# A change to a kernel

A Trainium2 kernel in Tile for eight cores. Each change is traced through the code before it is run; then its result is given, and at the end why.

## The inputs

From the reference program:

~~~python
kernel_name = 'mk_xattn_ffn_d1_seqx_r4_acd5a2'
~~~

The reference program's inputs, by name, type and shape, before any split over the cores:

~~~text
x: bfloat16 [16, 256, 256]
ctx_1024: bfloat16 [16, 256, 256]
L0_xattn_Wq: bfloat16 [256, 256]
L0_xattn_Wk: bfloat16 [256, 256]
L0_xattn_Wv: bfloat16 [256, 256]
L0_xattn_Wo: bfloat16 [256, 256]
L0_ffn_gate_w: bfloat16 [2, 256]
L0_ffn_w1: bfloat16 [2, 256, 1024]
L0_ffn_b1: bfloat16 [2, 1024]
L0_ffn_w2: bfloat16 [2, 1024, 256]
L0_ffn_b2: bfloat16 [2, 256]
L0_ffn_sw1: bfloat16 [256, 1024]
L0_ffn_sb1: bfloat16 [1024]
L0_ffn_sw2: bfloat16 [1024, 256]
L0_ffn_sb2: bfloat16 [256]
~~~

## The kernel

This version passes the check below.

~~~python
from contextlib import ExitStack
from concourse import mybir
from concourse.masks import make_identity
BF = mybir.dt.bfloat16
F32 = mybir.dt.float32
I32 = mybir.dt.int32
ALU = mybir.AluOpType
ACTF = mybir.ActivationFunctionType
AX = mybir.AxisListType
ET = mybir.EngineType
H = 16
SAFE = 80.0**2 / 16.0
def input_shard_spec():
    c = ("core_a", "core_b", "hbm")
    return {"x": (c, None, None), "ctx_1024": (c, None, None)}
def kernel(tc, ins, outs):
    nc = tc.nc
    x, ctx, out = ins["x"], ins["ctx_1024"], outs[0]
    Wq, Wk, Wv, Wo = (ins["L0_xattn_W" + c] for c in "qkvo")
    V = nc.vector
    S = nc.scalar
    P = nc.gpsimd
    T = nc.tensor
    with (
        tc.sbuf_pool(name="const", bufs=1) as cp,
        tc.sbuf_pool(name="work", bufs=2) as wp,
        tc.sbuf_pool(name="pt", bufs=6) as ptp,
        tc.psum_pool(name="ps", bufs=2) as ps,
        ExitStack() as phase,
    ):
        pools = {}
        xs = cp.tile([128, 2, 2, 256], BF, name="xs")
        cs = cp.tile([128, 2, 2, 256], BF, name="cs")
        wn = [cp.tile([128, 2, 256], BF, name=f"wn{i}") for i in range(4)]
        def ld(eng, dst, src):
            eng.dma_start(out=dst, in_=src)
        def wld(eng, i, w):
            ld(eng, wn[i][:], w.rearrange("(k p) d -> p k d", p=128))
        def xld(b):
            ld(nc.sync, xs[:, b], x[b].rearrange("(p s) d -> p s d", s=2))
        def cld(b):
            ld(nc.sync, cs[:, b], ctx[b].rearrange("(k p) d -> p k d", k=2))
        wld(nc.sync, 1, Wq)
        wld(nc.scalar, 0, Wk)
        xld(0)
        cld(0)
        xld(1)
        wld(nc.sync, 2, Wv)
        cld(1)
        wld(nc.sync, 3, Wo)
        rows = cp.tile([28, 128], BF, name="rows")
        b2 = cp.tile([3, 256], BF, name="b2")
        ld(nc.sync, rows[0:16, :], ins["L0_ffn_b1"].rearrange("e (j p) -> (e j) p", p=128))
        ld(nc.sync, rows[16:24, :], ins["L0_ffn_sb1"].rearrange("(j p) -> j p", p=128))
        ld(nc.sync, rows[24:28, :], ins["L0_ffn_gate_w"].rearrange("e (k p) -> (e k) p", p=128))
        ld(nc.sync, b2[0:2, :], ins["L0_ffn_b2"][:, :])
        ld(nc.sync, b2[2:3, :], ins["L0_ffn_sb2"].rearrange("(o d) -> o d", o=1))
        w1 = [cp.tile([128, 2, 1024], BF, name=f"w1_{e}") for e in range(3)]
        w2 = [cp.tile([128, 8, 256], BF, name=f"w2_{e}") for e in range(3)]
        for e in (2, 1, 0):
            src = ins["L0_ffn_sw1"] if e == 2 else ins["L0_ffn_w1"][e]
            ld(nc.sync, w1[e][:], src.rearrange("(k p) h -> p k h", p=128))
        for e in (2, 1, 0):
            src = ins["L0_ffn_sw2"] if e == 2 else ins["L0_ffn_w2"][e]
            ld(nc.sync, w2[e][:], src.rearrange("(j p) d -> p j d", p=128))
        ident = cp.tile([128, 128], BF, name="ident")
        warm = cp.tile([128, 256], BF, name="warm")
        mhalf = cp.tile([128, 2], F32, name="mhalf")
        mult = cp.tile([128, 1], F32, name="mult")
        ones = cp.tile([3, 128], BF, name="ones")
        vbd = [cp.tile([128, 2, H, 34], BF, name=f"vbd{b}") for b in range(2)]
        meo = cp.tile([128, 2], F32, name="meo")
        hind = cp.tile([128, 8], BF, name="hind")
        dia3 = cp.tile([128, 128], BF, name="dia3")
        hindw = cp.tile([128, 2, 8], BF, name="hindw")
        ones128 = cp.tile([128, 1], BF, name="ones128")
        wT = [cp.tile([128, 2, 256], BF, name=f"wT{i}") for i in range(4)]
        x1 = [cp.tile([128, 2, 256], F32, name=f"x1_{b}") for b in range(2)]
        x1b = [cp.tile([128, 2, 256], F32, name=f"x1b_{b}") for b in range(2)]
        ys = [[cp.tile([128, 256], BF, name=f"ys{b}{s}") for s in range(2)] for b in range(2)]
        every = [[cp.tile([128, 8, 256], BF, name=f"every{b}{s}") for s in range(2)] for b in range(2)]
        qT = [[cp.tile([128, 2, 256], BF, name=f"qT{b}{e}") for e in range(2)] for b in range(2)]
        kT = [[cp.tile([128, 2, 256], BF, name=f"kT{b}{e}") for e in range(2)] for b in range(2)]
        cT = [cp.tile([128, 2, 256], BF, name=f"cT{b}") for b in range(2)]
        xT = [cp.tile([128, 2, 256], BF, name=f"xT{b}") for b in range(2)]
        hT = [cp.tile([128, 24, 256], BF, name=f"hT{b}") for b in range(2)]
        ac = [cp.tile([128, 2, 4, 256], BF, name=f"ac{b}") for b in range(2)]
        bias = cp.tile([128, 28], F32, name="bias")
        gd = cp.tile([128, 2], F32, name="gd")
        gw = cp.tile([128, 2, 128], BF, name="gw")
        b2bc = cp.tile([128, 256], F32, name="b2bc")
        def mm(dt=F32):
            return ps.tile([128, 512 if dt == F32 else 1024], dt, tag="mm", name="mm")
        def pvt(dt=F32):
            return pools["sp"].tile([128, 512 if dt == F32 else 1024], dt, tag="pv", name="pv")
        def sct(dt=F32):
            return pools["at"].tile([128, 2, 512 if dt == F32 else 1024], dt, tag="sc", name="sc")
        def acopy(out, in_):
            S.activation(out=out, in_=in_, func=ACTF.Copy)
        def vcopy(out, in_):
            V.tensor_copy(out=out, in_=in_)
        def two(t):
            return t.rearrange("p (k f) -> p k f", k=2)
        def weight_T(i, copy, pt):
            pt = two(pt[:, 0:512])
            for ik in range(2):
                for ok in range(2):
                    T.transpose(pt[:, ik, ok * 128 : ok * 128 + 128], wn[i][:, ok, ik * 128 : ik * 128 + 128], ident[:])
            copy(out=wT[i][:], in_=pt)
        def token_T(src, o, copy, pt):
            pt = two(pt[:, 0:512])
            for k in range(2):
                for s in range(2):
                    T.transpose(pt[:, k, s * 128 : s * 128 + 128], src[:, s, k * 128 : k * 128 + 128], ident[:])
            copy(out=o[:], in_=pt)
        def ln_sums(src):
            st = wp.tile([128, 2, 6], F32, name="st")
            for s in range(2):
                V.bn_stats(out=st[:, s], in_=src[:, s])
            return st
        def ln_rstd(st):
            mv = wp.tile([128, 2, 2], F32, name="mv")
            rs = wp.tile([128, 2], F32, name="rs")
            for s in range(2):
                V.bn_aggr(out=mv[:, s], in_=st[:, s])
            V.tensor_scalar(out=rs[:], in0=mv[:, :, 1], scalar1=1e-5, scalar2=None, op0=ALU.add)
            P.tensor_tensor(out=rs[:], in0=rs[:], in1=mhalf[:], op=ALU.pow)
            return mv, rs
        def ln_stats(src):
            return ln_rstd(ln_sums(src))
        def ln_apply(src, mv, rs):
            xn = wp.tile([128, 2, 256], BF, name="xn")
            for s in range(2):
                V.tensor_scalar(
                    out=xn[:, s], in0=src[:, s], scalar1=mv[:, s, 0:1], scalar2=rs[:, s : s + 1],
                    op0=ALU.subtract, op1=ALU.mult,
                )
            return xn
        def proj_T(p, w, src, ot):
            for k in range(2):
                T.matmul(p, lhsT=wT[w][:, k, ot * 128 : ot * 128 + 128], rhs=src[:, k], start=k == 0, stop=k == 1)
        def k_odd(b, p, ot):
            S.activation(out=kT[b][1][:, ot], in_=p, func=ACTF.Copy, scale=meo[:, 1:2])
        def k_even(b, p, ot):
            S.activation(out=kT[b][0][:, ot], in_=p, func=ACTF.Copy, scale=meo[:, 0:1])
        def key_bounds(b, squares, pn):
            for ot in range(2):
                for s in range(2):
                    for i, sq in enumerate(squares[ot]):
                        T.matmul(
                            pn[:, ot, s], lhsT=sq[:, s * 128 : s * 128 + 128], rhs=hindw[:, ot],
                            start=i == 0, stop=i == len(squares[ot]) - 1,
                        )
            bad = cp.tile([128, 32], BF, name=f"bad{b}")
            V.tensor_scalar(
                out=bad[:], in0=pn.rearrange("p o s h -> p (o s h)"), scalar1=SAFE, scalar2=None, op0=ALU.is_gt
            )
            return bad
        def count_unsafe(b, bad, pf):
            T.matmul(pf[0:1, 0:32], lhsT=ones128[:], rhs=bad[:], start=True, stop=True)
            count = cp.tile([1, 1], I32, name=f"count{b}")
            with nc.allow_low_precision("whole numbers up to 128"):
                V.tensor_reduce(out=count[:], in_=pf[0:1, 0:32], axis=AX.X, op=ALU.max)
            return count
        def load_count(count):
            return nc.values_load(
                count[0:1, 0:1], engines=[ET.PE, ET.DVE], min_val=0, max_val=128,
                skip_runtime_bounds_check_because="a count of 128 tokens",
            )
        def values(b, p, copy):
            for s in range(2):
                for k in range(2):
                    T.matmul(p[:, s], lhsT=cT[b][:, k, s * 128 : s * 128 + 128], rhs=wT[2][:, k], start=k == 0, stop=k == 1)
            vs = wp.tile([128, 2, 256], BF, name="vs")
            copy(out=vs[:], in_=p)
            for c in range(2):
                pr_ = slice(64 * c, 64 * c + 64)
                P.tensor_copy(
                    out=vbd[b][pr_, :, :, 17 * c : 17 * c + 16], in_=vs[pr_].rearrange("p s (h d) -> p s h d", d=16)
                )
        def unit(n):
            return n // 4, n // 2 % 2, n % 2
        def qk(n, qs, ks):
            ot, e, w = unit(n)
            sc = sct()
            for kt in range(2):
                for i in range(2):
                    r = slice(32 * (2 * w + i), 32 * (2 * w + i) + 32)
                    T.matmul(
                        sc[:, i, kt * 256 : kt * 256 + 256],
                        lhsT=ks[e][r, ot, kt * 128 : kt * 128 + 128], rhs=qs[e][r, ot], start=True, stop=True,
                    )
            return sc
        def ex(sc, p, scale):
            S.activation(out=p[:].rearrange("p i k q -> p i (k q)"), in_=sc[:], func=ACTF.Exp, scale=scale)
        def ptile():
            return ptp.tile([128, 2, 2, 256], BF, name="p")
        def pv(b, n, pts, between):
            ot, e, _ = unit(n)
            o = sct() if (b, n) == (1, 6) else pools["pv"].tile([128, 2, 512], F32, name="o")
            for w in range(2):
                for i in range(2):
                    for s in range(2):
                        for kt in range(2):
                            f = 34 * (4 * i + 2 * s + kt)
                            T.matmul(
                                o[:, w, f : f + 34], lhsT=pts[w][:, i, kt, s * 128 : s * 128 + 128],
                                rhs=vbd[b][:, kt, 8 * ot + 4 * w + 2 * i + e], start=True, stop=True,
                            )
            between()
            ov = o[:, :, 0:272].rearrange("p w (i m f) -> p w i m f", i=2, f=17)
            rr = wp.tile([128, 2, 2, 8], F32, name="rr")
            V.reciprocal(
                out=rr[:].rearrange("p w i m -> p w (i m)"), in_=o[:, :, 0:272].rearrange("p w (n f) -> p w n f", f=17)[:, :, :, 16]
            )
            V.tensor_tensor(
                out=ac[b][:, :, :, 128 * ot : 128 * ot + 128].rearrange("p s c (w i e d) -> p e w i (s c) d", w=2, i=2, e=2)[:, e],
                in0=ov[:, :, :, :, 0:16],
                in1=rr[:].rearrange("p w i (m o) -> p w i m o", o=1).to_broadcast([128, 2, 2, 8, 16]),
                op=ALU.mult,
            )
        def shift_by_max(b):
            ind = cp.tile([128, 256], BF, name=f"ind{b}")
            mng = cp.tile([128, 2, 128], BF, name=f"mng{b}")
            rowc = cp.tile([128, 4], F32, name=f"rowc{b}")
            idc = ident[:].rearrange("p (g u d) -> p g u d", g=4, u=2)
            iv = ind[:].rearrange("p (c q) -> p c q", c=4)
            for e in range(2):
                V.memset(ind[:], 0.0)
                for c in range(4):
                    V.tensor_reduce(out=rowc[:, c : c + 1], in_=idc[:, :, 1 - e, c], axis=AX.X, op=ALU.add)
                    V.tensor_scalar(out=iv[:, c], in0=iv[:, c], scalar1=rowc[:, c : c + 1], scalar2=None, op0=ALU.add)
                V.tensor_scalar(out=qT[b][e][:], in0=qT[b][e][:], scalar1=meo[:, e : e + 1], scalar2=None, op0=ALU.mult)
                for s in range(2):
                    for ot in range(2):
                        V.memset(mng[:, ot], 0.0)
                        for g in range(4):
                            r = slice(32 * g, 32 * g + 32)
                            pm = mm()
                            T.matmul(
                                pm[:, 0:256], lhsT=qT[b][e][r, ot, s * 128 : s * 128 + 128], rhs=kT[b][e][r, ot],
                                start=True, stop=True,
                            )
                            c0 = 32 * g + 16 * (1 - e)
                            V.tensor_reduce(
                                out=mng[:, ot, c0 : c0 + 4],
                                in_=pm[:, 0:256].rearrange("p (c q) -> p c q", c=4),
                                axis=AX.X, op=ALU.max, negate=True,
                            )
                    for ot in range(2):
                        pmt = mm(BF)
                        T.transpose(pmt[:, 0:128], mng[:, ot], ident[:])
                        qs = qT[b][e][:, ot, s * 128 : s * 128 + 128]
                        V.tensor_tensor(out=qs, in0=qs, in1=pmt[:, 0:128], op=ALU.add)
                for ot in range(2):
                    V.tensor_tensor(out=kT[b][e][:, ot], in0=kT[b][e][:, ot], in1=ind[:], op=ALU.add)
        def out_proj(b, aT, po):
            for s in range(2):
                for k in range(2):
                    T.matmul(po[:, s], lhsT=aT[:, k, s * 128 : s * 128 + 128], rhs=wT[3][:, k], start=k == 0, stop=False)
                T.matmul(po[:, s], lhsT=ident[:], rhs=xs[:, b, s], start=False, stop=True)
        def gate_split(xT):
            pg = mm()
            for k in range(2):
                T.matmul(pg[:, 0:256], lhsT=gw[:, k], rhs=xT[:, k], start=k == 0, stop=k == 1)
            xe = wp.tile([128, 2, 2, 256], BF, name="xe")
            for k in range(2):
                V.scalar_tensor_tensor(out=xe[:, 1, k], in0=pg[:, 0:256], scalar=0.0, in1=xT[:, k], op0=ALU.is_gt, op1=ALU.mult)
            P.tensor_tensor(out=xe[:, 0], in0=xT[:], in1=xe[:, 1], op=ALU.subtract)
            return [xe[:, 0], xe[:, 1], xT]
        JS = list(range(16, 24)) + list(range(8, 16)) + list(range(0, 8))
        def hidden(b, j, xx, ph, on_act):
            e = j // 8
            for k in range(2):
                T.matmul(ph, lhsT=w1[e][:, k, (j % 8) * 128 : (j % 8) * 128 + 128], rhs=xx[:, k], start=k == 0, stop=k == 1)
            if on_act:
                S.activation(out=hT[b][:, j], in_=ph, func=ACTF.Relu, bias=bias[:, j : j + 1])
            else:
                V.tensor_scalar(out=hT[b][:, j], in0=ph, scalar1=bias[:, j : j + 1], scalar2=0.0, op0=ALU.add, op1=ALU.max)
        def late():
            return pools["ff"].tile([128, 512], F32, tag="late", name="late", bufs=2)[:, 0:256]
        def early():
            return pools["ff"].tile([128, 512], F32, tag="early", name="early", bufs=4)[:, 0:256]
        def hidden_n(b, n, xx):
            j = JS[n]
            ph = late() if (b or n > 6) and n % 3 == 0 else early()
            hidden(b, j, xx[j // 8], ph, n % 3 != 2 if b == 0 else n % 2 == 0)
        def ffn_out(b, s):
            py = late()
            for n, j in enumerate(JS):
                T.matmul(py, lhsT=hT[b][:, j, s * 128 : s * 128 + 128], rhs=w2[j // 8][:, j % 8], start=n == 0, stop=n == 23)
            V.tensor_tensor(out=ys[b][s][:], in0=py, in1=x1b[b][:, s], op=ALU.add)
        def after(b):
            st = {}
            def a0():
                st["aT"] = wp.tile([128, 2, 256], BF, name="aT")
                half(0, vcopy if b == 0 else acopy)
            def half(ot, copy=vcopy):
                pa = mm()[:, 0:256]
                for s in range(2):
                    for c in range(4):
                        T.matmul(
                            pa[:, s * 128 : s * 128 + 128], lhsT=ac[b][:, s, c, ot * 128 : ot * 128 + 128],
                            rhs=(dia3 if c == 3 else ident)[:], start=c == 0, stop=c == 3,
                        )
                copy(out=st["aT"][:, ot], in_=pa)
            def a1():
                half(1)
            def a2():
                st["po"] = two(mm()[:])
                out_proj(b, st["aT"], st["po"])
                st["sums"] = ln_sums(st["po"])
            def a3():
                st["ln"] = ln_rstd(st["sums"])
            def a4():
                st["xn"] = ln_apply(st["po"], *st["ln"])
            def a4b():
                acopy(x1[b][:], st["po"])
                P.tensor_tensor(
                    out=x1b[b][:], in0=x1[b][:],
                    in1=b2bc[:].rearrange("p (o d) -> p o d", o=1).to_broadcast([128, 2, 256]), op=ALU.add,
                )
            def a5():
                st["x2T"] = wp.tile([128, 2, 256], BF, name="x2T")
                token_T(st["xn"], st["x2T"], vcopy if b == 0 else acopy, mm(BF)[:])
            def a6():
                st["xx"] = gate_split(st["x2T"])
            return st, [a0, a1, a2, a3, a4, a4b, a5, a6]
        ev = [e[:] for es in every for e in es]
        with (
            tc.collective(replica_groups=[list(range(8))], shared_outs=ev, sems=4) as cc,
            tc.manual_schedule(engines={ET.PE, ET.Activation, ET.DVE, ET.Pool}),
        ):
            pools["at"] = phase.enter_context(tc.psum_pool(name="at", bufs=2))
            start = phase.enter_context(ExitStack())
            pools["sp"] = start.enter_context(tc.psum_pool(name="sp", bufs=2))
            V.memset(warm[:], 0.0)
            make_identity(nc, ident[:])
            P.memset(mhalf[:], -0.5)
            wps = sct()
            def pad(n):
                for _ in range(n):
                    T.matmul(wps[:, 0, 0:256], lhsT=warm[:, 0:128], rhs=warm[:], start=True, stop=True)
            pad(11)
            for r in range(4):
                V.memset(mult[32 * r : 32 * r + 32, :], float(r + 1))
            V.memset(ones[:], 1.0)
            V.memset(ones128[:], 1.0)
            V.memset(vbd[0][:], 0.0)
            for b in range(2):
                if b == 1:
                    P.memset(vbd[1][:], 0.0)
                for c in range(2):
                    (V if b == 0 else P).memset(vbd[b][64 * c : 64 * c + 64, :, :, 17 * c + 16 : 17 * c + 17], 1.0)
            idv = ident[:].rearrange("p (g e d) -> p e g d", g=4, e=2)
            for e in range(2):
                V.tensor_reduce(out=meo[:, e : e + 1], in_=idv[:, e], axis=AX.XY, op=ALU.add)
            with nc.allow_low_precision("sums of zeros and one 1"):
                V.tensor_reduce(out=hind[:], in_=ident[:].rearrange("p (h d) -> p h d", d=16), axis=AX.X, op=ALU.add)
            ln0 = ln_stats(xs[:, 0])
            weight_T(1, acopy, mm(BF)[:])
            weight_T(0, acopy, mm(BF)[:])
            token_T(cs[:, 0], cT[0], vcopy, pvt(BF)[:])
            gr = two(pvt()[:, 0:256])
            for ot in range(2):
                for k in range(2):
                    w = wT[1][:, k, ot * 128 : ot * 128 + 128]
                    T.matmul(gr[:, ot], lhsT=w, rhs=w, start=k == 0, stop=k == 1)
            sums1 = ln_sums(xs[:, 1])
            gab = cp.tile([128, 2, 128], BF, name="gab")
            S.activation(out=gab[:], in_=gr, func=ACTF.Abs)
            pad(1)
            pk = [mm(), mm()]
            k2 = [wp.tile([128, 256], BF, name="k2") for _ in range(2)]
            for ot in range(2):
                proj_T(pk[ot][:, 0:256], 0, cT[0], ot)
                S.activation(out=k2[ot][:], in_=pk[ot][:, 0:256], func=ACTF.Square)
            ph = pvt()[:, 0:16].rearrange("p (o h) -> p o h", o=2)
            for ot in range(2):
                T.matmul(ph[:, ot], lhsT=gab[:, ot], rhs=hind[:], start=True, stop=True)
            xn = ln_apply(xs[:, 0], *ln0)
            k_odd(0, pk[0][:, 0:256], 0)
            k_even(0, pk[0][:, 0:256], 0)
            hb = hind[:].rearrange("p (o h) -> p o h", o=1).to_broadcast([128, 2, 8])
            V.tensor_tensor(out=hindw[:], in0=ph, in1=hb, op=ALU.mult)
            ln1 = ln_rstd(sums1)
            k_odd(0, pk[1][:, 0:256], 1)
            k_even(0, pk[1][:, 0:256], 1)
            pad(2)
            x0p = pvt(BF)[:]
            token_T(xn, xT[0], lambda out, in_: None, x0p)
            bad0 = key_bounds(0, [[k2[0][:]], [k2[1][:]]], pvt()[:, 0:32].rearrange("p (o s h) -> p o s h", o=2, s=2))
            V.tensor_copy(out=xT[0][:], in_=two(x0p[:, 0:512]))
            pad(2)
            count0 = count_unsafe(0, bad0, pvt())
            xn1 = ln_apply(xs[:, 1], *ln1)
            pad(1)
            pq = pvt()[:, 0:256]
            proj_T(pq, 1, xT[0], 0)
            acopy(qT[0][0][:, 0], pq)
            pq = pvt()[:, 0:256]
            proj_T(pq, 1, xT[0], 1)
            acopy(qT[0][0][:, 1], pq)
            for ot in range(2):
                P.tensor_copy(out=qT[0][1][:, ot], in_=qT[0][0][:, ot])
            pad(3)
            start.close()
            pools["pv"] = phase.enter_context(tc.psum_pool(name="pv", bufs=1, reuse_waits="tile"))
            unsafe = load_count(count0)
            with tc.If(unsafe > 0):
                shift_by_max(0)
            pend = {}
            st = {}
            def start_unit(b, n):
                pend[b, n] = ptile()
                ex(qk(n, qT[b], kT[b]), pend[b, n], 0.25)
            def finish_pair(b, k, between=lambda: None):
                pv(b, 2 * k, [pend[b, 2 * k + w] for w in range(2)], between)
            def f_v0():
                values(0, two(mm()[:]), vcopy)
            def f_wv():
                weight_T(2, vcopy, mm(BF)[:])
            def f_c1():
                token_T(cs[:, 1], cT[1], vcopy, mm(BF)[:])
            def f_k1():
                pk = two(mm()[:])
                for ot in range(2):
                    proj_T(pk[:, ot], 0, cT[1], ot)
                k1 = wp.tile([128, 2, 256], BF, name="k1")
                vcopy(k1[:], pk)
                st["sq"] = wp.tile([128, 2, 256], BF, name="k21")
                V.tensor_tensor(out=st["sq"][:], in0=k1[:], in1=k1[:], op=ALU.mult)
                for e in range(2):
                    V.tensor_scalar(out=kT[1][e][:], in0=k1[:], scalar1=meo[:, e : e + 1], scalar2=None, op0=ALU.mult)
            def f_x1():
                token_T(xn1, xT[1], vcopy, mm(BF)[:])
            def f_q1():
                pq = two(mm()[:])
                for ot in range(2):
                    proj_T(pq[:, ot], 1, xT[1], ot)
                st["pq"] = pq
            def f_q1e():
                V.tensor_copy(out=qT[1][0][:], in_=st["pq"])
                P.tensor_copy(out=qT[1][1][:], in_=qT[1][0][:])
            def f_v1():
                values(1, two(mm()[:]), vcopy)
            def f_const():
                m = pools["pv"].tile([128, 2, 512], F32, name="o")[:, 0]
                T.matmul(m[:, 0:28], lhsT=rows[:], rhs=ident[0:28, 0:28], start=True, stop=True)
                T.matmul(m[:, 256:512], lhsT=ones[:], rhs=b2[:], start=True, stop=True)
                V.tensor_copy(out=bias[:], in_=m[:, 0:28])
                V.tensor_copy(out=b2bc[:], in_=m[:, 256:512])
                V.tensor_tensor(out=gd[:], in0=bias[:, 26:28], in1=bias[:, 24:26], op=ALU.subtract)
                P.tensor_copy(out=gw[:], in_=gd[:].rearrange("p (k o) -> p k o", o=1).to_broadcast([128, 2, 128]))
            def f_norm():
                pn = mm()[:, 0:32].rearrange("p (o s h) -> p o s h", o=2, s=2)
                st["bad1"] = key_bounds(1, [[st["sq"][:, ot]] for ot in range(2)], pn)
            def f_wo():
                weight_T(3, vcopy, mm(BF)[:])
            def f_flag():
                st["count1"] = count_unsafe(1, st["bad1"], mm())
            def f_if():
                with tc.If(load_count(st["count1"]) > 0):
                    shift_by_max(1)
            s0, steps0 = after(0)
            s1, steps1 = after(1)
            P.tensor_scalar(out=dia3[:], in0=ident[:], scalar1=mult[:], scalar2=None, op0=ALU.mult)
            def f_pad(n):
                p = mm()
                for _ in range(n):
                    T.matmul(p[:, 0:256], lhsT=warm[:, 0:128], rhs=warm[:], start=True, stop=True)
            def pair(b, k, between=lambda: None):
                return lambda: finish_pair(b, k, between)
            def fill(n):
                return lambda: f_pad(n)
            steps = (
                [f_wv, f_c1], [f_x1, f_v0, f_const], [f_k1], [f_q1, f_norm, f_q1e, pair(0, 0, f_flag)],
                [f_v1], [f_if, pair(0, 1)], [f_wo, fill(1)], [pair(0, 2)],
                [steps0[0]], [pair(0, 3)], [fill(2)], [steps0[1]],
                [pair(1, 0), steps0[2]], [pair(1, 1, steps0[3])], [fill(4), steps0[4]], [fill(5), steps0[6], pair(1, 2), steps1[0]],
            )
            for n, todo in enumerate(steps):
                start_unit(n // 8, n % 8)
                for f in todo:
                    f()
            steps0[7]()
            finish_pair(1, 3)
            phase.close()
            pools["ff"] = phase.enter_context(tc.psum_pool(name="ff", bufs=2, reuse_waits="tile"))
            late()
            def send(b, s):
                cc.remote_dma_broadcast_einops(every[b][s][:], ys[b][s][:], remote_sem=cc.sems[2 * b + s], repeat="R p f -> S p R f")
            n = 0
            for f, k in zip([steps0[5], steps1[1], steps1[2], steps1[3], steps1[4]], (6, 4, 4, 4, 6)):
                f()
                for _ in range(k):
                    hidden_n(0, n, s0["xx"])
                    n += 1
            ffn_out(0, 0)
            send(0, 0)
            steps1[5]()
            steps1[6]()
            ffn_out(0, 1)
            send(0, 1)
            steps1[7]()
            for n in range(24):
                hidden_n(1, n, s1["xx"])
            for s in range(2):
                ffn_out(1, s)
                send(1, s)
            for b in range(2):
                for s in range(2):
                    cc.wait_inc(cc.sems[2 * b + s], 16, acquire=[every[b][s][:]])
        ov = out.rearrange("(r b) (p s) d -> b s p r d", b=2, s=2)
        for b in range(2):
            for s in range(2):
                nc.sync.dma_start(out=ov[b, s], in_=every[b][s][:])
~~~

## The check

Each version is built for the chip and then run in the instruction-level simulator with its race detector on. The run must end, and the outputs must be finite and agree with the reference within bounds. A version can fail by a data race, a semaphore race, a deadlock, NaN or inf, wrong values, a read of memory that it has not written, or a refusal by the build. The simulator fills memory that was never written with NaN and refuses most reads of bytes that still belong to an earlier tile. Tile gives a tile its slot at its first write; tiles of one tag take their slots in the order in which the code first writes them, while other ready work may be reordered; a deadlock over slots is found when the kernel is built.

## Change 1, to the kernel above

~~~diff
--- before.py
+++ after.py
@@ -167,12 +167,13 @@
                 count[0:1, 0:1], engines=[ET.PE, ET.DVE], min_val=0, max_val=128,
                 skip_runtime_bounds_check_because="a count of 128 tokens",
             )
-        def values(b, p, copy):
+        def values_mm(b, p):
             for s in range(2):
                 for k in range(2):
                     T.matmul(p[:, s], lhsT=cT[b][:, k, s * 128 : s * 128 + 128], rhs=wT[2][:, k], start=k == 0, stop=k == 1)
+        def values(b, p):
             vs = wp.tile([128, 2, 256], BF, name="vs")
-            copy(out=vs[:], in_=p)
+            vcopy(vs[:], p)
             for c in range(2):
                 pr_ = slice(64 * c, 64 * c + 64)
                 P.tensor_copy(
@@ -384,8 +385,7 @@
             hb = hind[:].rearrange("p (o h) -> p o h", o=1).to_broadcast([128, 2, 8])
             V.tensor_tensor(out=hindw[:], in0=ph, in1=hb, op=ALU.mult)
             ln1 = ln_rstd(sums1)
-            k_odd(0, pk[1][:, 0:256], 1)
-            k_even(0, pk[1][:, 0:256], 1)
+            weight_T(2, acopy, sct(BF)[:, 0])
             pad(2)
             x0p = pvt(BF)[:]
             token_T(xn, xT[0], lambda out, in_: None, x0p)
@@ -393,7 +393,7 @@
             V.tensor_copy(out=xT[0][:], in_=two(x0p[:, 0:512]))
             pad(2)
             count0 = count_unsafe(0, bad0, pvt())
-            xn1 = ln_apply(xs[:, 1], *ln1)
+            V.tensor_scalar(out=kT[0][0][:, 1], in0=pk[1][:, 0:256], scalar1=meo[:, 0:1], scalar2=None, op0=ALU.mult)
             pad(1)
             pq = pvt()[:, 0:256]
             proj_T(pq, 1, xT[0], 0)
@@ -401,9 +401,11 @@
             pq = pvt()[:, 0:256]
             proj_T(pq, 1, xT[0], 1)
             acopy(qT[0][0][:, 1], pq)
+            k_odd(0, pk[1][:, 0:256], 1)
             for ot in range(2):
                 P.tensor_copy(out=qT[0][1][:, ot], in_=qT[0][0][:, ot])
-            pad(3)
+            v0p = two(mm()[:])
+            values_mm(0, v0p)
             start.close()
             pools["pv"] = phase.enter_context(tc.psum_pool(name="pv", bufs=1, reuse_waits="tile"))
             unsafe = load_count(count0)
@@ -416,12 +418,10 @@
                 ex(qk(n, qT[b], kT[b]), pend[b, n], 0.25)
             def finish_pair(b, k, between=lambda: None):
                 pv(b, 2 * k, [pend[b, 2 * k + w] for w in range(2)], between)
-            def f_v0():
-                values(0, two(mm()[:]), vcopy)
-            def f_wv():
-                weight_T(2, vcopy, mm(BF)[:])
+            values(0, v0p)
             def f_c1():
                 token_T(cs[:, 1], cT[1], vcopy, mm(BF)[:])
+                st["xn1"] = ln_apply(xs[:, 1], *ln1)
             def f_k1():
                 pk = two(mm()[:])
                 for ot in range(2):
@@ -433,7 +433,7 @@
                 for e in range(2):
                     V.tensor_scalar(out=kT[1][e][:], in0=k1[:], scalar1=meo[:, e : e + 1], scalar2=None, op0=ALU.mult)
             def f_x1():
-                token_T(xn1, xT[1], vcopy, mm(BF)[:])
+                token_T(st["xn1"], xT[1], vcopy, mm(BF)[:])
             def f_q1():
                 pq = two(mm()[:])
                 for ot in range(2):
@@ -443,7 +443,9 @@
                 V.tensor_copy(out=qT[1][0][:], in_=st["pq"])
                 P.tensor_copy(out=qT[1][1][:], in_=qT[1][0][:])
             def f_v1():
-                values(1, two(mm()[:]), vcopy)
+                p = two(mm()[:])
+                values_mm(1, p)
+                values(1, p)
             def f_const():
                 m = pools["pv"].tile([128, 2, 512], F32, name="o")[:, 0]
                 T.matmul(m[:, 0:28], lhsT=rows[:], rhs=ident[0:28, 0:28], start=True, stop=True)
@@ -474,7 +476,7 @@
             def fill(n):
                 return lambda: f_pad(n)
             steps = (
-                [f_wv, f_c1], [f_x1, f_v0, f_const], [f_k1], [f_q1, f_norm, f_q1e, pair(0, 0, f_flag)],
+                [f_c1, f_const], [f_k1, f_x1], [f_q1], [f_norm, f_q1e, pair(0, 0, f_flag)],
                 [f_v1], [f_if, pair(0, 1)], [f_wo, fill(1)], [pair(0, 2)],
                 [steps0[0]], [pair(0, 3)], [fill(2)], [steps0[1]],
                 [pair(1, 0), steps0[2]], [pair(1, 1, steps0[3])], [fill(4), steps0[4]], [fill(5), steps0[6], pair(1, 2), steps1[0]],
~~~

### Trace

1. The hunks in order.
   - `values` splits into `values_mm` (PE into `p`) and `values` (`vcopy` to `vs`, then Pool copies into `vbd[b]`).
   - `k_odd`/`k_even` for ot=1 leave their place; `weight_T(2, acopy, sct(BF)[:, 0])` enters, using tag `sc`, `wn[2]`, `wT[2]`.
   - `ln_apply(xs[:, 1], *ln1)` leaves; a DVE `tensor_scalar` writes `kT[0][0][:, 1]` from `pk[1]`.
   - `k_odd(0, pk[1]...)` comes after the two q copies; `pad(3)` becomes `v0p = two(mm()[:])` and `values_mm(0, v0p)`.
   - `f_v0` and `f_wv` vanish; `values(0, v0p)` stands after the first `tc.If`.
   - `f_c1` makes `st["xn1"]`; `f_x1` reads it; `f_v1` calls both halves.
   - `steps` is reordered in its first four entries.

2. PSUM space. `ps` holds 2 banks, `at` 2 slots of 2 banks, `sp` 2 banks: 8 in all. A `sct(BF)` tile is 2 x 1024 x 2 bytes, the same 4 KiB as the F32 form. No pool or tag is added, so the total stays at 8. After `start.close()`, `pv` with one two-bank slot takes the place of `sp`.

3. Tag `sc`. `wps` is the first tile and `weight_T(2)` the second, so both slots are taken. Does `start_unit(0, 0)` find one? The last use of `wps` is now `pad(1)`, ahead of the q projections, and the reader of the `wT[2]` tile is an ACT copy issued before the q copies. Both accessors come before `qk(0, ...)` on their queues, so either slot frees without needing anything later. The transposes fill `pt[:, 0:512]`, 1 KiB of the first bank, and the copy reads exactly those elements. BF out of BF in matches the other transposes.

4. Tag `mm` up to the If. The order is `weight_T(1)`, `weight_T(0)`, `pk[0]`, `pk[1]`, `v0p`. The readers of `pk[0]` are the Square and the ot=0 `k_odd`/`k_even`, all on ACT before `values_mm`. So `v0p` can take the slot of `pk[0]`. `pk[1]` is read by the Square, by the DVE `tensor_scalar`, and by the late `k_odd`. None of these waits on `v0p`.

5. Tag `mm` inside `shift_by_max(0)`. Here `v0p` is live: its only reader is `vcopy(vs[:], p)` on DVE after the If. Does the second `pm` need that slot, which would be a cycle of PE waiting on DVE behind the same If? With strict alternation it would. The language describes slots as coming from a free pool. The existing lines give an independent test: `po` is allocated in `a2` at unit 12 and last read by `a4b`, after the attention units. Between them, `fill(4)`, `fill(5)`, `a5`, `steps1[0]` and `a6` each allocate an `mm` tile. Alternation would bring the second of these to `po`'s slot while `a4b` lies behind on the queues; that code builds. So the other slot serves repeatedly.

6. Does one slot suffice inside the branch? Each `pm` gets one matmul and one DVE reduce before the next `pm`; each `pmt` gets one transpose and one DVE add. No iteration holds two. The first trip needs `pk[1]` free, which awaits ACT's `k_odd` before the branch; the middle trips need only the preceding reduce or add; the last `pmt` frees after its add. With the branch skipped, `vcopy` still follows PE's finished matmuls. No cycle appears.

7. `pk[1]` has readers on ACT and DVE in one bank. Could they collide? Both are reads, but the skill page on PSUM says reads against reads collide too. Tile's bank tracking orders any same-bank pair of two engines within a tensor, so the pair is serialised. The waits go in program order: Square, DVE, `k_odd`. DVE reaches its read after `count0`'s reduce, which depends on PE matmuls issued earlier and on `k2`, which ACT wrote earlier still. ACT's `k_odd` follows the q copies, whose PE work needs `xT[0]`, written by DVE before the `tensor_scalar`. No loop.

8. Is all of `kT[0]` written before `qk`? ot=0 comes from ACT `k_odd`/`k_even`; `kT[0][0][:, 1]` from DVE with `meo[:, 0:1]`, the even mask; `kT[0][1][:, 1]` from `k_odd` with `meo[:, 1:2]`. That is the same product in the same places. The new operand mix is legal: PSUM fp32 input, an SBUF [128,1] fp32 scalar and BF SBUF output on VectorE.

9. Values for b=0. `values_mm` needs `cT[0]` (DVE copy early) and `wT[2]` (ACT copy in the new spot): both precede it. Each `p[:, s]` is 256 fp32, and group s=0 finishes before s=1 starts, so clearing the bank's bits between closed groups loses nothing. `vbd[0]` gets its zeros and ones on DVE first, then the Pool copies, then its first read in `pair(0, 0)` at unit 3. The ones column at 17c+16 is not overwritten by 17c to 17c+15.

10. The moved `xn1`. `ln1`'s `mv` and `rs` are second in their two slots; the next taker is `a3` at unit 13, long after `f_c1` at unit 0. `xn` slot 1 is written in `f_c1` and read in `f_x1` at unit 1. `st` is the outer dictionary, created before any step runs, and `after` shadows it only locally.

11. Reordered steps. Unit 0: `f_c1` fills `cT[1]`; `f_const` takes the sole `o` slot and its readers are the next DVE copies. Unit 1: `f_k1` reads `cT[1]`, sets `st["sq"]`; `f_x1` fills `xT[1]`. Unit 2: `f_q1` holds `st["pq"]`. Unit 3: `f_norm` takes the other `mm` slot, `f_q1e` frees `pq`, then `f_flag` allocates after `pn` is read out into `bad`. Unit 4: `f_v1` with `wT[2]` and `cT[1]` ready. There are still 16 entries, and no removed name is called.

12. Weighing. The riskiest new access is `v0p` held across the If while `shift_by_max(0)` allocates the same tag; the long life of `po` together with one-at-a-time use in the branch closes it. The remaining doubt is how the builder treats a PSUM tile live over a branch. The forecast is a pass.

Verdict before the run: it passes the check (chance of passing: 85 in 100).

### Result

The version deadlocked.

~~~text
concourse.bass_interp.DeadlockException: Deadlock detected!
Tile mm_362 (needed by I-347, BassTileConditionalBlock from kernel.py::412) is waiting for a slot of tag 'mm' (without tag= or offset=, a tile's tag is its name) of pool 'ps' (bufs=2); only 1 of that tag's slots is held (by mm_334), but this control-flow block can't start until as many are free as its body uses.
If the tiles on a line above must be live at the same time, raise bufs= for their tag or give some of them another tag.
Core 0, ins I-504, InstTensorCopy from kernel.py::101 deadlocked waiting for instruction I-347, BassTileConditionalBlock from kernel.py::412 to start in instruction I-504
Core 0, ins I-505, InstTensorCopy from kernel.py::179 deadlocked waiting for instruction I-504, InstTensorCopy from kernel.py::101 to complete in instruction I-505
Core 0, ins I-506, InstTensorCopy from kernel.py::179 deadlocked waiting for instruction I-504, InstTensorCopy from kernel.py::101 to complete in instruction I-506
Core 0, ins I-506, InstTensorCopy from kernel.py::179 deadlocked waiting for instruction I-505, InstTensorCopy from kernel.py::179 to start in instruction I-506
Core 0, ins I-507, InstTensorScalarPtr from kernel.py::469 deadlocked waiting for instruction I-506, InstTensorCopy from kernel.py::179 to start in instruction I-507
Core 0, ins I-510, InstMatmult from kernel.py::190 deadlocked waiting for instruction I-425, InstTensorTensor from kernel.py::257 to complete in instruction I-510
Core 0, ins I-510, InstMatmult from kernel.py::190 deadlocked waiting for instruction I-389, InstTensorTensor from kernel.py::255 to complete in instruction I-510
Core 0, ins I-510, InstMatmult from kernel.py::190 deadlocked waiting for instruction I-360, InstTensorScalarPtr from kernel.py::234 to complete in instruction I-510
Core 0, ins I-510, InstMatmult from kernel.py::190 deadlocked waiting for instruction I-421, InstTensorTensor from kernel.py::255 to complete in instruction I-510
[cut]
~~~

## Trying a fix

The first lines say that I-347, the conditional block from line 412, needs `mm_362`, that `mm_334` holds one of the two `mm` slots, and that the block cannot start until as many are free as its body uses. `shift_by_max(0)` uses both, through its succession of `pm` and `pmt` tiles. The held tile is likely `v0p`, filled by `values_mm(0, v0p)` before the If. Its only reader, the `vcopy` in `values(0, v0p)`, was put after the If: I-504 from line 101 waits for I-347 to start, while I-347 waits for that copy to release the slot. The message is cut; its later lines shown are followers. A repair must read `v0p` out before the branch. Moving `values(0, v0p)` up keeps the early matmuls and needs no more PSUM.

~~~diff
--- before.py
+++ after.py
@@ -407,4 +407,5 @@
             v0p = two(mm()[:])
             values_mm(0, v0p)
+            values(0, v0p)
             start.close()
             pools["pv"] = phase.enter_context(tc.psum_pool(name="pv", bufs=1, reuse_waits="tile"))
@@ -419,5 +420,4 @@
             def finish_pair(b, k, between=lambda: None):
                 pv(b, 2 * k, [pend[b, 2 * k + w] for w in range(2)], between)
-            values(0, v0p)
             def f_c1():
                 token_T(cs[:, 1], cT[1], vcopy, mm(BF)[:])
~~~

The copy now waits only for matmuls ahead of the branch, so `v0p` is released first; `pk[1]` is released by the earlier `k_odd`, leaving both slots free. The Pool copies need only `vs` and the DVE memsets of `vbd[0]`. The second If finds the tile of `f_v1` already copied and `pq` read. No tile or bank is added. The remaining risk is a fault in the reordered first units that the deadlock hid; none appears in the code. Chance of passing: 91 in 100.

The patched version passed the check.

The pass confirms that reading `v0p` out ahead of the branch cures the deadlock and that no second fault was hidden behind it; nothing ran on a chip. The added order is small: the `vs` copy on DVE now precedes the branch, so its placement behind the branch is given up. The early matmuls stay. The try's "must" was too strong: putting `v0p` in a tile of tag `sc`, which `shift_by_max` never allocates, would also keep the `mm` slots free for the block; no printed run tests it.

## Why change 1 failed

The deciding rule comes from the message: a control-flow block starts only when as many slots of a tag are free as its body uses. It counts for the block as a whole, not for each `pm` or `pmt` in turn. Before the change, `f_v0` took its `mm` tile after the If and copied it out in the same step, so no `mm` tile stayed live across the block.

On a chip. The build stops while the instructions are being ordered, so no program exists and nothing reaches a chip.

The trace in hindsight. Steps 5 and 6 went wrong. Step 5 saw that `v0p` is live over the If. Step 6 asked "Does one slot suffice inside the branch?" and answered from one-at-a-time use, as if the branch drew slots while running. Tile schedules an `If` as a discrete unit whose instructions cannot be interleaved with outside ones. The trace did not ask whether the whole block waits for its slots.

The evidence from `po` shows slot reuse in straight-line code only, so its conclusion does not carry over to a block. The second block, in `f_if`, was a printed contrast: `st["pq"]` and the tiles of `f_norm`, `f_flag` and `f_v1` all have their readers before it, so none spans it.

Step 6's "No cycle appears" and the closing argument of step 12 fail for the same reason. Step 12 did name the right access and the right doubt, and the patched version removes that access by ending the life of `v0p` before the branch.

To carry over. When a change makes a tile live across a `tc.If`, check whether the block's body allocates the same tag of the same pool: the block starts only when as many slots are free as its body uses, so a holder read only after the block can deadlock the build even if the body uses one tile at a time.
